# A change to a kernel

A Trainium2 kernel in raw Bass. Each change is traced through the code before it is run; then its result is given, and at the end why.

## The inputs

From the reference program:

~~~python
kernel_name = 'mk_adaln_d1_jaxref_r8_c7fc19'
~~~

The reference program's inputs, by name, type and shape:

~~~text
L0_attn_x: float32 [8, 512, 256]
L0_attn_Wq: float32 [256, 256]
L0_attn_bq: float32 [256]
L0_attn_Wk: float32 [256, 256]
L0_attn_bk: float32 [256]
L0_attn_Wv: float32 [256, 256]
L0_attn_bv: float32 [256]
L0_attn_Wbeta: float32 [256, 2]
L0_attn_bbeta: float32 [2]
L0_attn_Walpha: float32 [256, 2]
L0_attn_balpha: float32 [2]
L0_ffn_router_w: float32 [32, 256]
L0_ffn_gate_w: float32 [32, 96, 256]
L0_ffn_up_w: float32 [32, 96, 256]
L0_ffn_down_w: float32 [32, 256, 96]
L0_c: float32 [8, 256]
L0_wmod: float32 [256, 1536]
~~~

## The kernel

This version passes the check below. Parts that the changes do not touch are left out, as marked.

~~~python
from contextlib import ExitStack
import concourse.bass as bass
from concourse import mybir
F32 = mybir.dt.float32
BF16 = mybir.dt.bfloat16
I32 = mybir.dt.int32
U32 = mybir.dt.uint32
ALU = mybir.AluOpType
ACT = mybir.ActivationFunctionType
AX = mybir.AxisListType.X
P = 128
TOP_K = 4
SLOTS = 8
TAIL = 4
# ... lines 15 to 19 left out
class Chain:
    def __init__(self, eng, sem, per):
        self.eng, self.sem, self.per = eng, sem, per
    def begin(self, round_):
        self.base, self.n = round_ * self.per, 0
    def done(self, ins):
        ins.then_inc(self.sem, 1)
        self.n += 1
    def reached(self):
        return self.sem, self.base + self.n
    def wait(self):
        self.eng.wait_ge(*self.reached())
    def then(self, ins):
        self.done(ins)
        self.wait()
    def end(self):
        assert self.n == self.per, (self.n, self.per)
def build(nc, x, wqk, wv, wab, bqk, bv, bab, cT, wmod, rw, gu, dw, out):
    NB, T, D = x.shape
    E = rw.shape[2]
    I = dw.shape[0]
    KT = D // P
    NC = T // P
    H = D // P
    NU = NC * H
    NT = NB * NC
# ... lines 46 to 50 left out
    NMOD = 5
# ... lines 52 to 54 left out
    mod_rows = nc.dram_tensor("mod_rows", [NB, NMOD * D], F32).ap()
    ctx = ExitStack()
    with ctx:
        def sb(name, shape, dt=F32, c=ctx):
            return c.enter_context(nc.sbuf_tensor(name, shape, dt))
        def sem(name):
            return ctx.enter_context(nc.semaphore(name))
        bank = [ctx.enter_context(nc.psum_tensor(f"bank{i}", [P, 512], F32)) for i in range(8)]
        x_all = sb("x_all", [P, NT, D])
# ... lines 64 to 78 left out
        mod_b = sb("mod_b", [P, NB, 4 * D])
# ... lines 80 to 92 left out
        def sa(name, shape, dt=F32):
            return sb(name, shape, dt, phase_a)
# ... lines 95 to 97 left out
        bqk_sb = sa("bqk_sb", [P, 4])
        bv8 = sa("bv8", [NB, D])
        bab_sb = sa("bab_sb", [P, 4])
        cT_sb = sa("cT_sb", [P, KT, NB])
        c_act = sa("c_act", [P, 2, KT, NB])
        rw_sb = sa("rw_sb", [P, KT, E])
        mod8 = sa("mod8", [NB, NMOD, D])
# ... lines 105 to 123 left out
        xn2 = sa("xn2", [P, NC, D])
# ... lines 125 to 138 left out
        stats2 = sa("stats2", [P, NC, 6])
        mv2 = sa("mv2", [P, NC, 2])
# ... lines 141 to 146 stand in the diff
        idx8 = sa("idx8", [P, NC, 8], U32)
        idxf = sa("idxf", [P, NC, TOP_K])
# ... lines 149 to 172 left out
        wmod_sb = rows[:, :, :, :, :].rearrange("p a c k f -> p (a c k f)")[:, 0:KT * 6 * D]\
            .rearrange("p (k f) -> p k f", k=KT)
# ... lines 175 to 191 stand in the diff
        dve_h2 = sem("dve_h2")
        dve_pos = sem("dve_pos")
        dve_pre = sem("dve_pre")
        dve_scalars = sem("dve_scalars")
        dve_stats2 = sem("dve_stats2")
        dve_table = sem("dve_table")
# ... lines 198 to 209 stand in the diff
        h2_ready = sem("h2_ready")
        hT_ready = sem("hT_ready")
# ... lines 212 to 219 left out
        loaded = sem("loaded")
        logits_done = sem("logits_done")
# ... lines 222 to 234 stand in the diff
        pool_made = sem("pool_made")
        pos_done = sem("pos_done")
        qk_done = sem("qk_done")
        qk_evac = sem("qk_evac")
# ... lines 239 to 244 stand in the diff
        skw_ready = sem("skw_ready")
        slots_ready = sem("slots_ready")
# ... lines 247 to 249 left out
        table_stored = sem("table_stored")
        to_end_ready = sem("to_end_ready")
# ... lines 252 to 262 stand in the diff
        ye_done = sem("ye_done")
        ye_ready = sem("ye_ready")
# ... lines 265 to 268 left out
        g_loaded = [sem(f"g_loaded{i}") for i in range(TAIL)]
        out_stored = [sem(f"out_stored{i}") for i in range(TAIL)]
# ... lines 271 to 278 left out
        def wait(eng, sem_, value):
            if not (isinstance(value, int) and value <= 0):
                eng.wait_ge(sem_, value)
        def wait_apart(eng, reached, *waits):
            waits = [(sem_, value if isinstance(value, int) else eng.to_reg(value)) for sem_, value in waits]
            eng.wait_ge(*reached)
            for sem_, value in waits:
                wait(eng, sem_, value)
        v_bank = [bank[i] for i in (4, 0, 1, 4)]
        def unit(u):
            return slice((u % 4) * P, (u % 4 + 1) * P)
# ... lines 290 to 315 stand in the diff
                                 x[b].rearrange("(c p) f -> p c f", p=P)).then_inc(x_loaded, 16)
                sp.wait_ge(x1_done, NC * NB)
                sp.wait_ge(hT_ready, NB + 1)
                sp.dma_start(gu_sb[:, :, :], gu).then_inc(weights_loaded, 16)
                sp.wait_ge(h2_ready, NB)
                sp.dma_start(dw_sb, dw).then_inc(weights_loaded, 16)
                sp.wait_ge(table_ready, 1)
                with nc.allow_non_contiguous_dma(reason="a small table is turned over"):
                    sp.dma_start(table_dram.rearrange("j p -> p j"), table_i[:, :, :].rearrange("p a g -> p (a g)"))\
                        .then_inc(table_stored, 16)
                sp.wait_ge(table_stored, 16)
                rows_and_experts = table_dram[0:2 * NG, :]
                sp.dma_start(table_row[:, :, :, :].rearrange("o a g p -> o (a g p)"),
                             rows_and_experts.rearrange("(o j) p -> o (j p)", o=1)).then_inc(table_loaded, 16)
                sp.dma_start(repeated[:, :], table_dram[2 * NG:3 * NG, :].rearrange("(o j) p -> o (j p)", o=1)
                             .broadcast_to([P, NG * P])).then_inc(table_loaded, 16)
            @block.gpsimd
            def _(pool):
# ... lines 334 to 348 left out
                pool.tensor_copy(iota_e[:, :], iota_i[:, :]).then_inc(constants, 1)
# ... lines 350 to 356 left out
                def step(s, j, par, f, a, r):
# ... lines 358 to 362 left out
                    if r:
                        wait_apart(pool, (pool_made, 9), (slots_ready, s - 1), (rows_copied, s - 1))
                        for c in range(NC):
                            for k in range(TOP_K):
                                u = c * TOP_K + k
                                pool.indirect_dma_start(
                                    out=routed, out_offset=bass.IndirectOffsetOnAxis(ap=slot_u[:, par, u:u + 1], axis=0),
                                    in_=rows[:, par, c, k, :], in_offset=None).then_inc(scattered[par], 16)
                steps(pool, step)
                for par in range(2):
                    pool.wait_ge(scattered[par], 16 + 16 * NC * TOP_K * NB // 2)
# ... lines 374 to 380 stand in the diff
                    act.activation(ln[:, :], value_in[:, :], ACT.Ln).then_inc(ln_done, 1)
                    act.wait_ge(ln_done, round_ + 1)
                    act.activation(y[:, :], ln[:, :], ACT.Exp, scale=-0.5).then_inc(exp_done, 1)
                def modulate(b, at):
                    act.wait_ge(xnT_done, b + 1)
                    for kt in range(KT):
                        ins = act.activation(hT[:, kt, :], bank[kt][:, :], ACT.Identity,
                                             scale=scaleT[:, kt, bass.ds(at, 1)], bias=shiftT[:, kt, bass.ds(at, 1)])
                    ins.then_inc(hT_ready, 1)
                def projected(s, par, g):
                    act.wait_ge(qk_done, 4 * s + g + 1)
                    dst = (kT if g < H else qT)[:, par, g % H, :]
                    at = (g + H) % 4
                    act.activation(dst, bank[2 + g % 2][:, :], ACT.Identity, bias=bqk_sb[:, at:at + 1])\
                        .then_inc(qk_evac, 1)
                def copy_rows(par, tiles):
                    for c in tiles:
                        ins = act.activation(rows[:, par, c, 1:TOP_K, 0:D],
                                             rows[:, par, c, 0:1, 0:D].broadcast_to([P, TOP_K - 1, D]), ACT.Copy)
                    return ins
# ... lines 401 to 416 stand in the diff
                        act.wait_ge(norms_in, s + 1)
# ... lines 418 to 421 left out
                    if r:
                        for kt in range(KT):
                            act.wait_ge(h2T_done, KT * (s - 2) + kt + 1)
                            act.activation(h2T[:, kt, :], bank[4][:, :], ACT.Copy).then_inc(h2T_evac, 1)
# ... lines 426 to 445 left out
                    if f:
# ... lines 447 to 451 left out
                        for u in range(NU):
                            ins = act.activation(decay[:, u, :], bank[2 + u // 4][:, unit(u)], ACT.Exp, bias=ncla[:, u:u + 1])
                        ins.then_inc(decay_done, 1)
                        if a:
                            act.wait_ge(x1_done, NC * s)
                        for q in range(2):
                            ins = act.activation(cdecay[:, 4 * q:4 * q + 4, :].rearrange("p a b -> p (a b)"),
# ... lines 459 to 479 stand in the diff
                    for kt in range(KT):
# ... lines 481 to 487 stand in the diff
                        pe.wait_ge(qk_evac, 4 * s)
# ... lines 489 to 493 left out
                def y_and_delta(s, par, c):
# ... lines 495 to 497 left out
                    wait(pe, x1_done, t - 1)
# ... lines 499 to 518 left out
                def project(s, g):
                    if g == 0:
                        wait(pe, cdecay_done, s)
                    if g >= 2:
                        pe.wait_ge(qk_evac, 4 * s + g - 1)
                    at = (g + H) % 4
                    for kt in range(KT):
                        ins = pe.matmul(bank[2 + g % 2][:, :], wqk_sb[:, kt, at * P:(at + 1) * P], hT[:, kt, :],
                                        start=kt == 0, stop=kt == KT - 1)
                    ins.then_inc(qk_done, 1)
                def h2_transpose(s, par, kt):
                    if kt == 0:
                        pe.wait_ge(h2_ready, s - 1)
                        pe.wait_ge(base_ready, s - 1)
                    else:
                        pe.wait_ge(h2T_evac, KT * (s - 2) + kt)
                    for c in range(NC):
                        ins = pe.transpose(bank[4][:, c * P:(c + 1) * P],
# ... lines 537 to 542 stand in the diff
                        if r:
                            pe.wait_ge(base_ready, s - 1)
                        for c in range(NC):
                            if c == NC - 1:
                                pe.wait_ge(v_evac, NC * s + 1)
                            for kt in range(KT):
                                ins = pe.matmul(v_bank[c][:, 0:D + 4], hT[:, kt, c * P:(c + 1) * P], wvb[:, par, kt, :],
                                                start=kt == 0, stop=kt == KT - 1)
# ... lines 551 to 563 stand in the diff
                                  lnout[:, :, 0:H], start=True, stop=True)
# ... lines 565 to 587 left out
                    if r:
                        pe.wait_ge(h2T_evac, KT * (s - 1))
# ... lines 590 to 618 left out
            @block.vector
            def _(dve):
                before = Chain(dve, dve_before, 2 * NC + 4)
                after = Chain(dve, dve_after, NC + 3)
# ... lines 623 to 629 stand in the diff
                    ch.then(dve.scalar_tensor_tensor(out=t[:, :], in0=y[:, :], scalar=-0.5, in1=y[:, :],
                                                     op0=ALU.mult, op1=ALU.mult))
                    ch.then(dve.tensor_tensor(t[:, :], t[:, :], x[:, :], ALU.mult))
                    ch.then(dve.scalar_tensor_tensor(out=y[:, :], in0=t[:, :], scalar=1.5, in1=y[:, :],
                                                     op0=ALU.add, op1=ALU.mult))
                def input_stats(b, at, keys):
                    ch = before
                    ch.begin(b)
                    wait_apart(dve, (constants, 1), (x_loaded, 16 * at + 16))
# ... lines 639 to 641 left out
                    wait_apart(dve, (constants, 1), ch.reached())
                    for c in range(NC):
                        ch.done(dve.bn_aggr(mv[:, c, :], stats[:, c, :]))
                    ch.wait()
# ... lines 646 to 651 left out
                def input_rsqrt(b):
                    dve.wait_ge(norms_exp, b + 1)
                    newton(before, rs_in, rs_y, rs_t)
                    before.end()
                def normalise_input(b, at):
                    for c in range(NC):
                        ins = dve.tensor_scalar(xn[:, c:c + 1, :], x_all[:, bass.ds(NC * at + c, 1), :],
                                                mv[:, c, 0:1], rs_y[:, c:c + 1], ALU.subtract, ALU.mult)
                    ins.then_inc(xn_ready, 1)
# ... lines 661 to 665 left out
                dve.tensor_scalar(c_act[:, 0, :, :], c_act[:, 0, :, :], 1.0, None, ALU.add).then_inc(c_silu, 1)
                dve.wait_ge(c_silu, 1)
                dve.reciprocal(c_act[:, 1, :, :], c_act[:, 0, :, :]).then_inc(c_silu, 1)
                dve.wait_ge(c_silu, 2)
                dve.tensor_tensor(c_act[:, 1, :, :], c_act[:, 1, :, :], cT_sb[:, :, :], ALU.mult).then_inc(c_silu, 1)
                dve.memset(mask[:, NC, :], 0.0).then_inc(c_silu, 1)
                dve.wait_ge(constants, 1)
                pre.begin(0)
# ... lines 674 to 697 stand in the diff
                    dve.wait_ge(scores_done, t + 1)
# ... lines 699 to 701 left out
                    wait(dve, y_done, t - 1)
                    for h in range(H):
                        u = c * H + h
                        ins = dve.scalar_tensor_tensor(
# ... lines 706 to 708 left out
                def update(s, c):
# ... lines 710 to 712 left out
                    if c < NC - 1:
                        wait(dve, state_ready, (NC - 1) * (s - 1) + c)
                        for h in range(H):
# ... lines 716 to 719 left out
                            else:
                                ins = dve.scalar_tensor_tensor(
# ... lines 722 to 725 left out
                    dve.tensor_tensor(xt, y[:, 0:D].rearrange("p (a f) -> p a f", a=1), xt, ALU.add)\
                        .then_inc(x1_done, 1)
                def step(s, j, par, f, a, r):
                    if r:
                        ch = after
                        ch.begin(s - 2)
                        wait_apart(dve, (constants, 1), (dve_stats2, NC * (s - 1)))
                        for c in range(NC):
                            ch.done(dve.bn_aggr(mv2[:, c, :], stats2[:, c, :]))
                        ch.wait()
                        dve.tensor_scalar(rs2_in[:, :], mv2[:, :, 1], LN_EPS, None, ALU.add).then_inc(after_in, 1)
                    if f:
                        zc.begin(s)
                        for c in range(NC):
                            dve.wait_ge(v_done, NC * s + c + 1)
                            dve.tensor_tensor(v_sb[:, par, c:c + 1, :], v_bank[c][:, 0:D].rearrange("p (a f) -> p a f", a=1),
                                              mod_b[:, bass.ds(s, 1), D:2 * D], ALU.add)
                            dve.tensor_tensor(zt[:, c, :], v_bank[c][:, D:D + 4], bab_sb[:, :], ALU.add)\
                                .then_inc(v_evac, 1)
                        dve.wait_ge(v_evac, NC * (s + 1))
# ... lines 746 to 751 stand in the diff
                        dve.wait_ge(ez_ready, s + 1)
                        zc.then(dve.tensor_scalar(lnin[:, :, :], ez[:, :, :], 1.0, None, ALU.add))
# ... lines 754 to 768 stand in the diff
                        dve.wait_ge(cdecay_done, s)
                        dve.tensor_tensor(
                            qsT[:, :, P:T].rearrange("p h (c t) -> p h c t", t=P),
                            qT[:, 1 - par, :, P:T].rearrange("p h (c t) -> p h c t", t=P),
                            cdecay[:, H:NU, :].rearrange("p (c h) t -> p h c t", h=H), ALU.mult).then_inc(qs_ready, 1)
                    if f:
                        dve.wait_ge(la_ready, s + 1)
                        zc.done(dve.scalar_tensor_tensor(out=beta[:, :, :], in0=zt[:, :, H:4], scalar=0.0,
                                                         in1=lnout[:, :, H:4], op0=ALU.max, op1=ALU.add))
                        dve.wait_ge(clas_done, s + 1)
                        dve.tensor_scalar(ncla[:, :], bank[4][:, 0:NU], -1.0, None, ALU.mult).then_inc(ncla_ready, 1)
                        dve.wait_ge(ncla_ready, s + 1)
# ... lines 781 to 787 stand in the diff
                        dve.wait_ge(scattered[par], 16 + 16 * NC * TOP_K * (j - 1))
                        dve.tensor_tensor(rows[:, par, :, 0, 0:D], xn2[:, :, :],
                                          mod_b[:, bass.ds(s - 2, 1), 3 * D:4 * D].broadcast_to([P, NC, D]),
                                          ALU.add).then_inc(h2_ready, 1)
                        h2c.end()
# ... lines 793 to 800 left out
                    if f:
                        input_rsqrt(s + 1)
                        zc.done(dve.tensor_tensor(s_attn[:, :], beta[:, :, :].rearrange("p a b -> p (a b)"),
                                                  rs_y[:, NC:NR], ALU.mult))
                        zc.wait()
# ... lines 806 to 811 stand in the diff
                            .then_inc(logits_read, 1)
                    if f:
                        normalise_input(s + 1, (s + 1) % NB)
                    if r:
                        top_experts(s, par)
# ... lines 817 to 832 stand in the diff
                    ch.begin(0)
                    dve.wait_ge(base_ready, NB + 1)
                    ch.then(dve.tensor_tensor(counts[:, :], base[:, :], region0[:, :], ALU.subtract))
                    ch.then(dve.tensor_scalar(counts_i[:, :], counts[:, :], float(P - 1), None, ALU.add))
                    ch.done(dve.tensor_scalar(last_at[:, :], counts[:, :], float(P), 0.0, ALU.subtract, ALU.max))
                    ch.then(dve.tensor_scalar(blocks_i[:, :], counts_i[:, :], P.bit_length() - 1, None, ALU.logical_shift_right))
                    ch.done(dve.tensor_tensor(last_step[:, 0:E - 1], last_at[:, 1:E], last_at[:, 0:E - 1], ALU.subtract))
# ... lines 840 to 847 left out
                    dve.tensor_reduce(expert[:, :], passed[:, :, :], AX, ALU.add).then_inc(expert_ready, 1)
                    ch.then(dve.tensor_reduce(first[:, :], starts[:, :, :], AX, ALU.max))
                    dve.wait_ge(expert_ready, 1)
# ... lines 851 to 854 left out
                    dve.tensor_scalar(start[:, :], start[:, :], last_at[:, 0:1], None, ALU.add).then_inc(expert_ready, 1)
                    ch.then(dve.tensor_scalar(first[:, :], first[:, :], float(P), None, ALU.mult))
                    dve.wait_ge(expert_ready, 2)
                    ch.then(dve.tensor_tensor(start[:, :], start[:, :], first[:, :], ALU.min))
                    ch.done(dve.tensor_tensor(table[:, 2, :], first[:, :], start[:, :], ALU.subtract))
                    dve.tensor_scalar(table[:, 1, :], expert[:, :], float(E - 1), None, ALU.min).then_inc(expert_ready, 1)
                    ch.then(dve.scalar_tensor_tensor(out=table[:, 0, :], in0=expert[:, :], scalar=float(REGION),
                                                     in1=start[:, :], op0=ALU.mult, op1=ALU.add))
                    dve.wait_ge(expert_ready, 3)
# ... lines 864 to 868 left out
                def top_experts(s, par):
                    ch = topc
                    ch.begin(s - 2)
                    wait_apart(dve, (constants, 1), (logits_read, s - 1))
                    for c in range(NC):
                        ch.done(dve.max(top8[:, c, :], logits[:, c, :]))
                    wait_apart(dve, (constants, 1), ch.reached())
                    dve.tensor_tensor(etop[:, :, :], top8[:, :, 0:TOP_K],
                                      top8[:, :, 0:1].broadcast_to([P, NC, TOP_K]), ALU.subtract).then_inc(etop_ready, 1)
                    for c in range(NC):
                        ch.done(dve.max_index(idx8[:, c, :], top8[:, c, :], logits[:, c, :]))
                    ch.wait()
# ... lines 881 to 918 left out
        gb_sb = se("gb_sb", [P, NB, D])
# ... lines 920 to 922 left out
        gate = se("gate", [P, 2, I])
# ... lines 924 to 926 left out
        yk = se("yk", [P, TAIL, TOP_K * D])
        ysum = se("ysum", [P, TAIL, 2 * D])
        ysum2 = se("ysum2", [P, TAIL, D])
        res = se("res", [P, TAIL, D])
        def block_steps(eng, body, which=None, lag=0):
            flat = table_row[:, :, :, :].rearrange("o a g p -> o (a g p)")
            def entries(i, back, count):
                if which is None:
                    return None
                _, values = nc.values_load_multi_w_load_instructions(
# ... lines 937 to 952 left out
        with nc.Block() as block:
            @block.sync
            def _(sp):
                def load(i, j, q, found):
                    if not has(i, 0):
                        return
                    wait(sp, ye_ready, i - SLOTS + 1)
                    sp.dma_start(xe[:, q, :], routed[bass.ds(found(q, 0), P), :]).then_inc(xe_loaded[q], 16)
                block_steps(sp, load, which=0)
                sp.dma_start(gb_sb[:, :, :], mod_rows[:, 4 * D:5 * D].partition_broadcast(P)).then_inc(gb_loaded, 16)
            @block.gpsimd
            def _(pool):
                def store(i, j, q, found):
                    if not has(i, 0):
                        return
                    wait_apart(pool, (bidx_ready, 2), (ye_ready, i + 1))
                    pool.indirect_dma_start(
                        out=weighted, out_offset=bass.IndirectOffsetOnAxis(ap=dest[:, q:q + 1].bitcast(U32), axis=0),
                        in_=ye[:, q, :], in_offset=None, bounds_check=N * TOP_K - 1, oob_is_err=False)\
                        .then_inc(y_stored[q], 16)
                block_steps(pool, store)
            @block.vector
            def _(dve):
                dve.wait_ge(table_ready, 2)
                def step(i, j, q, found):
                    p1, p2 = (q - 1) % 2, q % 2
                    if has(i, 0):
                        dve.wait_ge(xeT_done, i + 1)
                        wait(dve, gu_done, i - 1)
                        dve.tensor_copy(xeT[:, q % 2, :, :].rearrange("p k t -> p (k t)"), bank[q % 2][:, 0:D])\
                            .then_inc(xeT_evac, 1)
                        if not (isinstance(j, int) and j == 0):
                            dve.wait_ge(y_stored[q], 16 * j)
                        dve.tensor_scalar(dest[:, q:q + 1], xe[:, q, D + 1:D + 2].bitcast(I32), skip_id[:, bass.ds(i, 1)],
                                          None, ALU.add).then_inc(dest_ready, 1)
                    if has(i, 1):
                        dve.wait_ge(silu_done, i)
                        wait(dve, hhT_done, i - 2)
                        dve.tensor_tensor(hh[:, p1, :], bank[2 + p1][:, I:2 * I], gate[:, p1, :], ALU.mult)\
                            .then_inc(hh_ready, 1)
                    if has(i, 2):
                        dve.wait_ge(hhT_done, i - 1)
                        wait(dve, ye_done, i - 3)
                        dve.tensor_copy(hhT[:, p2, :], bank[4 + p2][0:I, 0:P]).then_inc(hhT_evac, 1)
                block_steps(dve, step)
            @block.scalar
            def _(act):
                def step(i, j, q, found):
                    p1 = (q - 1) % 2
                    if has(i, 1):
                        act.wait_ge(gu_done, i)
                        wait(act, hh_ready, i - 2)
                        act.activation(gate[:, p1, :], bank[2 + p1][:, 0:I], ACT.Silu).then_inc(silu_done, 1)
                    if has(i, 3):
                        q3 = (q - 3) % SLOTS
                        act.wait_ge(ye_done, i - 2)
                        act.wait_ge(dest_ready, i - 2)
                        act.activation(ye[:, q3, :], bank[6 + p1][:, 0:D], ACT.Copy, scale=xe[:, q3, D:D + 1])\
                            .then_inc(ye_ready, 1)
                block_steps(act, step)
            @block.tensor
            def _(pe):
                pe.wait_ge(weights_loaded, 16 * 2)
                def step(i, j, q, found):
                    p0, p1 = q % 2, (q - 1) % 2
                    if has(i, 0):
                        pe.wait_ge(xe_loaded[q], 16 * (j + 1))
                        wait(pe, xeT_evac, i - 1)
# ... lines 1021 to 1023 left out
                    if has(i, 1):
                        pe.wait_ge(xeT_evac, i)
                        wait(pe, hh_ready, i - 2)
# ... lines 1027 to 1031 left out
                    if has(i, 2):
                        pe.wait_ge(hh_ready, i - 1)
                        wait(pe, hhT_evac, i - 3)
                        pe.transpose(bank[4 + p0][0:I, 0:P], hh[:, p0, :], ident[:, :]).then_inc(hhT_done, 1)
                    if has(i, 3):
                        pe.wait_ge(hhT_evac, i - 2)
                        wait(pe, ye_ready, i - 4)
# ... lines 1039 to 1042 left out
        with nc.Block() as block:
            @block.sync
            def _(sp):
                for q in range(SLOTS):
                    sp.wait_ge(y_stored[q], 16 * NBLK // SLOTS)
# ... lines 1048 to 1053 stand in the diff
                    load(0, c)
# ... lines 1055 to 1085 stand in the diff
                with act.Fori(0, NB) as j:
                    for c in range(NC):
                        act.wait_ge(out_ready, NC * j + c + 1)
                        act.dma_start(flat[bass.ds((NC * j + c) * P, P), :], res[:, c, :]).then_inc(out_stored[c], 16)
                for c in range(NC):
                    act.wait_ge(out_stored[c], 16 * NB)
        phase_b.close()
    return nc
def kernel(L0_attn_x, L0_attn_Wq, L0_attn_bq, L0_attn_Wk, L0_attn_bk, L0_attn_Wv, L0_attn_bv, L0_attn_Wbeta,
# ... lines 1095 to 1102 left out
    D = L0_attn_x.shape[2]
    E, I, _ = L0_ffn_gate_w.shape
# ... lines 1105 to 1127 left out
~~~

## The check

Each version is built for the chip and then run in the instruction-level simulator with its race detector on. The run must end, and the outputs must be finite and agree with the reference within bounds. A version can fail by a data race, a semaphore race, a deadlock, NaN or inf, wrong values, a read of memory that it has not written, or a refusal by the build. The simulator fills memory that was never written with NaN and refuses most reads of bytes that still belong to an earlier tile.

## Change 1, to the kernel above

~~~diff
--- before.py
+++ after.py
@@ -141,6 +141,7 @@
         ksum = sa("ksum", [P, NU])
         NR = NC + NU
         rs_in, rs_ln, rs_y, rs_t = (sa(n, [P, NR]) for n in ("rs_in", "rs_ln", "rs_y", "rs_t"))
+        neg_mean = sa("neg_mean", [P, NC])
         rs2_in, rs2_ln, rs2_y, rs2_t = (sa(n, [P, NC]) for n in ("rs2_in", "rs2_ln", "rs2_y", "rs2_t"))
         logits = sa("logits", [P, NC, E])
         top8 = sa("top8", [P, NC, 8])
@@ -175,17 +176,21 @@
         after_exp = sem("after_exp")
         after_in = sem("after_in")
         after_ln = sem("after_ln")
+        after_scaled = sem("after_scaled")
         attn_ready = sem("attn_ready")
         base_ready = sem("base_ready")
         bidx_ready = sem("bidx_ready")
         c_exp = sem("c_exp")
+        c_loaded = sem("c_loaded")
         c_silu = sem("c_silu")
         cdecay_done = sem("cdecay_done")
         claB_done = sem("claB_done")
         clas_done = sem("clas_done")
+        cols_mm = sem("cols_mm")
         cols_ready = sem("cols_ready")
         constants = sem("constants")
         decay_done = sem("decay_done")
+        dest_ready = sem("dest_ready")
         diff_ready = sem("diff_ready")
         dve_after = sem("dve_after")
         dve_before = sem("dve_before")
@@ -198,12 +203,12 @@
         dve_top = sem("dve_top")
         etop_exp = sem("etop_exp")
         etop_ready = sem("etop_ready")
+        expert_ready = sem("expert_ready")
         ez_ready = sem("ez_ready")
-        expert_ready = sem("expert_ready")
+        first_sum = sem("first_sum")
+        gate_rows_ready = sem("gate_rows_ready")
+        gated = sem("gated")
         gb_loaded = sem("gb_loaded")
-        dest_ready = sem("dest_ready")
-        first_sum = sem("first_sum")
-        gated = sem("gated")
         gu_done = sem("gu_done")
         h2T_done = sem("h2T_done")
         h2T_evac = sem("h2T_evac")
@@ -222,13 +227,15 @@
         logits_read = sem("logits_read")
         mask_ready = sem("mask_ready")
         masked = sem("masked")
-        mod_mm = sem("mod_mm")
+        mod_first = sem("mod_first")
         mod_spread = sem("mod_spread")
+        mod_spread2 = sem("mod_spread2")
         mod_stored = sem("mod_stored")
         ncla_ready = sem("ncla_ready")
         norms_exp = sem("norms_exp")
         norms_in = sem("norms_in")
         norms_ln = sem("norms_ln")
+        other_sum = sem("other_sum")
         out_ready = sem("out_ready")
         pads_ready = sem("pads_ready")
         pads_stored = sem("pads_stored")
@@ -239,6 +246,7 @@
         qs_ready = sem("qs_ready")
         rows8_ready = sem("rows8_ready")
         rows_copied = sem("rows_copied")
+        rows_mm = sem("rows_mm")
         scores_done = sem("scores_done")
         second_sum = sem("second_sum")
         silu_done = sem("silu_done")
@@ -252,11 +260,13 @@
         v_done = sem("v_done")
         v_evac = sem("v_evac")
         weights_loaded = sem("weights_loaded")
+        wmod_loaded = sem("wmod_loaded")
         wvb_ready = sem("wvb_ready")
         x1_done = sem("x1_done")
         x_loaded = sem("x_loaded")
         xeT_done = sem("xeT_done")
         xeT_evac = sem("xeT_evac")
+        xn2_ready = sem("xn2_ready")
         xnT_done = sem("xnT_done")
         xn_ready = sem("xn_ready")
         y_done = sem("y_done")
@@ -290,26 +300,31 @@
         with nc.Block() as block:
             @block.sync
             def _(sp):
-                sp.dma_start(cT_sb[:, :, :], cT).then_inc(loaded, 16)
-                sp.dma_start(wmod_sb, wmod).then_inc(loaded, 16)
+                sp.dma_start(cT_sb[:, :, :], cT).then_inc(c_loaded, 16)
+                sp.dma_start(x_all[:, 0:NC, :], x[0].rearrange("(c p) f -> p c f", p=P)).then_inc(x_loaded, 16)
+                sp.dma_start(wmod_sb, wmod).then_inc(wmod_loaded, 16)
+                sp.dma_start(bqk_sb[:, :], bqk).then_inc(loaded, 16)
                 sp.dma_start(bv8[:, :], bv.broadcast_to([NB, D])).then_inc(loaded, 16)
-                sp.dma_start(x_all[:, 0:NC, :], x[0].rearrange("(c p) f -> p c f", p=P)).then_inc(x_loaded, 16)
                 sp.dma_start(wqk_sb[:, :, :], wqk).then_inc(loaded, 16)
                 sp.dma_start(wv_sb[:, :, :], wv).then_inc(loaded, 16)
                 for par in range(2):
                     sp.dma_start(wvb[:, par, :, D:D + 4], wab).then_inc(loaded, 16)
-                sp.dma_start(bqk_sb[:, :], bqk).then_inc(loaded, 16)
                 sp.dma_start(bab_sb[:, :], bab.broadcast_to([P, 4])).then_inc(loaded, 16)
                 sp.dma_start(rw_sb[:, :, :], rw).then_inc(loaded, 16)
+                sp.wait_ge(x_loaded, 16)
+                sp.dma_start(x_all[:, NC:2 * NC, :], x[1].rearrange("(c p) f -> p c f", p=P)).then_inc(x_loaded, 16)
+                sp.wait_ge(gate_rows_ready, 1)
+                sp.dma_start(mod_rows[:, 0:2 * D], mod8[:, 0:2, :].rearrange("p a b -> p (a b)")).then_inc(mod_stored, 16)
+                sp.wait_ge(mod_stored, 16)
+                sp.dma_start(mod_b[:, 0:1, 0:2 * D], mod_rows[0:1, 0:2 * D].partition_broadcast(P)).then_inc(mod_first, 16)
+                sp.dma_start(mod_b[:, 1:NB, 0:2 * D], mod_rows[1:NB, 0:2 * D].partition_broadcast(P)).then_inc(mod_spread, 16)
+                sp.wait_ge(rows8_ready, 1)
+                sp.dma_start(mod_rows[:, 2 * D:5 * D], mod8[:, 2:5, :].rearrange("p a b -> p (a b)")).then_inc(mod_stored, 16)
+                sp.wait_ge(mod_stored, 32)
+                sp.dma_start(mod_b[:, :, 2 * D:4 * D], mod_rows[:, 2 * D:4 * D].partition_broadcast(P)).then_inc(mod_spread2, 16)
                 sp.wait_ge(pads_ready, 2)
                 sp.dma_start(routed[0:TRASH, :].rearrange("(e r) f -> r e f", r=REGION)[0:P],
                              pad_rows[:, :].unsqueeze(1).broadcast_to([P, E, ROW])).then_inc(pads_stored, 16)
-                sp.wait_ge(x_loaded, 16)
-                sp.dma_start(x_all[:, NC:2 * NC, :], x[1].rearrange("(c p) f -> p c f", p=P)).then_inc(x_loaded, 16)
-                sp.wait_ge(rows8_ready, 1)
-                sp.dma_start(mod_rows, mod8[:, :, :].rearrange("p a b -> p (a b)")).then_inc(mod_stored, 16)
-                sp.wait_ge(mod_stored, 16)
-                sp.dma_start(mod_b[:, :, :], mod_rows[:, 0:4 * D].partition_broadcast(P)).then_inc(mod_spread, 16)
                 for b in range(2, NB):
                     sp.wait_ge(x_loaded, 16 * b)
                     sp.dma_start(x_all[:, b * NC:(b + 1) * NC, :],
@@ -374,7 +389,7 @@
             @block.scalar
             def _(act):
                 act.preload_act_table_set("natural_log_exp_and_others")
-                act.wait_ge(loaded, 16 * 10)
+                act.wait_ge(c_loaded, 16)
                 act.activation(c_act[:, 0, :, :], cT_sb[:, :, :], ACT.Exp, scale=-1.0).then_inc(c_exp, 1)
                 def rsqrt_start(value_in, ln, y, ready, ln_done, exp_done, round_):
                     act.wait_ge(ready, round_ + 1)
@@ -401,16 +416,29 @@
                 rsqrt_start(rs_in, rs_ln, rs_y, norms_in, norms_ln, norms_exp, 0)
                 act.wait_ge(cols_ready, 2)
                 modulate(0, 0)
+                act.wait_ge(loaded, 16 * 8)
                 def step(s, j, par, f, a, r):
                     if r:
                         rsqrt_start(rs2_in, rs2_ln, rs2_y, after_in, after_ln, after_exp, s - 2)
                     if f:
+                        if not a:
+                            projected(s, par, 0)
+                            projected(s, par, 1)
                         act.wait_ge(z_ready, s + 1)
                         act.activation(ez[:, :, :], zz[:, :, :], ACT.Exp, scale=-1.0).then_inc(ez_ready, 1)
-                        projected(s, par, 0)
+                        if a:
+                            projected(s, par, 0)
+                    if r:
+                        act.wait_ge(after_scaled, s - 1)
+                        for c in range(NC):
+                            ins = act.activation(xn2[:, c:c + 1, :], x_all[:, bass.ds(NC * (s - 2) + c, 1), :], ACT.Identity,
+                                                 scale=rs2_y[:, c:c + 1], bias=neg_mean[:, c:c + 1])
+                        ins.then_inc(xn2_ready, 1)
+                    if f:
                         act.wait_ge(lnin_ready, s + 1)
                         act.activation(lnout[:, :, :], lnin[:, :, :], ACT.Ln).then_inc(la_ready, 1)
-                        projected(s, par, 1)
+                        if a:
+                            projected(s, par, 1)
                         act.wait_ge(diff_ready, s + 1)
                         act.activation(to_end[:, :], end_diff[:, :], ACT.Exp).then_inc(to_end_ready, 1)
                         act.wait_ge(kTk_done, s + 1)
@@ -459,21 +487,9 @@
                                                  bank[2 + q][:, :], ACT.Exp)
                         ins.then_inc(cdecay_done, 1)
                 steps(act, step)
+                act.preload_act_table(ACT.Silu)
             @block.tensor
             def _(pe):
-                pe.wait_ge(constants, 1)
-                pe.wait_ge(c_silu, 3)
-                for i in range(3):
-                    for kt in range(KT):
-                        pe.matmul(bank[i][0:NB, :], c_act[:, 1, kt, :], wmod_sb[:, kt, i * 512:(i + 1) * 512],
-                                  start=kt == 0, stop=kt == KT - 1)
-                for i in range(4):
-                    for kt in range(KT):
-                        ins = pe.matmul(bank[3][:, i * NB:(i + 1) * NB], wmod_sb[:, kt, i * P:(i + 1) * P],
-                                        c_act[:, 1, kt, :], start=kt == 0, stop=kt == KT - 1)
-                ins.then_inc(mod_mm, 1)
-                pe.wait_ge(rows8_ready, 1)
-                pe.wait_ge(cols_ready, 2)
                 def transpose_input(b):
                     pe.wait_ge(xn_ready, b + 1)
                     wait(pe, kw_done, b)
@@ -481,7 +497,21 @@
                         for c in range(NC):
                             ins = pe.transpose(bank[kt][:, c * P:(c + 1) * P], xn[:, c, kt * P:(kt + 1) * P], ident[:, :])
                     ins.then_inc(xnT_done, 1)
-                transpose_input(0)
+                pe.wait_ge(constants, 1)
+                pe.wait_ge(c_silu, 3)
+                pe.wait_ge(wmod_loaded, 16)
+                for i in range(4):
+                    for kt in range(KT):
+                        ins = pe.matmul(bank[3][:, i * NB:(i + 1) * NB], wmod_sb[:, kt, i * P:(i + 1) * P],
+                                        c_act[:, 1, kt, :], start=kt == 0, stop=kt == KT - 1)
+                ins.then_inc(cols_mm, 1)
+                for i, (at, n) in enumerate(((2 * D, D), (3 * D, 2 * D), (5 * D, D))):
+                    for kt in range(KT):
+                        ins = pe.matmul(bank[4 + i][0:NB, 0:n], c_act[:, 1, kt, :], wmod_sb[:, kt, at:at + n],
+                                        start=kt == 0, stop=kt == KT - 1)
+                    ins.then_inc(rows_mm, 1)
+                    if i == 0:
+                        transpose_input(0)
                 def scores(s, par, c):
                     wait(pe, attn_ready, NC * (s - 1) + c)
                     if c == 0:
@@ -537,6 +567,12 @@
                                            rows[:, par, c, 0, kt * P:(kt + 1) * P], ident[:, :])
                     ins.then_inc(h2T_done, 1)
                 def step(s, j, par, f, a, r):
+                    if f and not a:
+                        pe.wait_ge(hT_ready, 1)
+                        pe.wait_ge(loaded, 16 * 8)
+                        project(s, 0)
+                        project(s, 1)
+                        pe.wait_ge(rows8_ready, 1)
                     if f:
                         pe.wait_ge(hT_ready, s + 1)
                         pe.wait_ge(wvb_ready, s + 1)
@@ -551,13 +587,14 @@
                             ins.then_inc(v_done, 1)
                     if a:
                         scores(s, par, 0)
-                    if f:
+                    if f and a:
                         project(s, 0)
                     if a:
                         y_and_delta(s, par, 0)
                         scores(s, par, 1)
-                    if f:
+                    if f and a:
                         project(s, 1)
+                    if f:
                         pe.wait_ge(la_ready, s + 1)
                         pe.wait_ge(v_evac, NC * (s + 1))
                         pe.matmul(bank[4][:, 0:NU].rearrange("p (a b) -> p a b", b=H), tri_incl[:, :],
@@ -623,7 +660,7 @@
                 stats2_chain = Chain(dve, dve_stats2, NC)
                 pre = Chain(dve, dve_pre, 10)
                 zc = Chain(dve, dve_scalars, 5)
-                h2c = Chain(dve, dve_h2, NC + 1)
+                h2c = Chain(dve, dve_h2, 1)
                 topc = Chain(dve, dve_top, 2 * NC + 2)
                 posc = Chain(dve, dve_pos, 8)
                 def newton(ch, x, y, t):
@@ -674,24 +711,28 @@
                 pre.done(dve.tensor_scalar(region0[:, :], iota_e[:, :], float(REGION), None, ALU.mult))
                 dve.tensor_scalar(base[:, :], iota_e[:, :], float(REGION), None, ALU.mult).then_inc(base_ready, 1)
                 input_stats(0, 0, False)
-                dve.wait_ge(mod_mm, 1)
+                dve.wait_ge(cols_mm, 1)
                 cols = bank[3][:, 0:4 * NB].rearrange("p (i k b) -> p i k b", i=2, b=NB)
                 dve.tensor_copy(shiftT[:, :, :], cols[:, 0, :, :]).then_inc(cols_ready, 1)
                 dve.tensor_scalar(scaleT[:, :, :], cols[:, 1, :, :], 1.0, None, ALU.add).then_inc(cols_ready, 1)
-                for i, (g, at) in enumerate(((bank[1][0:NB, 0:D], 0), (bank[2][0:NB, D:2 * D], 4))):
+                input_rsqrt(0)
+                normalise_input(0, 0)
+                def gate(i, g, at):
                     pre.then(dve.tensor_scalar(gate8[:, i, 0, :], g, -1.0, None, ALU.mult))
                     pre.done(dve.scalar_tensor_tensor(out=gate8[:, i, 0, :], in0=g, scalar=0.25, in1=gate8[:, i, 0, :],
                                                       op0=ALU.max, op1=ALU.max))
                     pre.then(dve.tensor_scalar(gate8[:, i, 1, :], g, 0.0, 2.0, ALU.is_ge, ALU.mult))
                     pre.then(dve.scalar_tensor_tensor(out=mod8[:, at, :], in0=gate8[:, i, 1, :], scalar=-1.0,
                                                       in1=gate8[:, i, 0, :], op0=ALU.add, op1=ALU.mult))
-                pre.done(dve.tensor_tensor(mod8[:, 1, :], mod8[:, 0, :], bv8[:, :], ALU.mult))
-                pre.done(dve.tensor_scalar(mod8[:, 2, :], bank[2][0:NB, 0:D], 1.0, None, ALU.add))
-                pre.wait()
-                dve.tensor_copy(mod8[:, 3, :], bank[1][0:NB, D:2 * D]).then_inc(rows8_ready, 1)
-                input_rsqrt(0)
-                normalise_input(0, 0)
-                dve.wait_ge(mod_spread, 16)
+                dve.wait_ge(rows_mm, 1)
+                gate(0, bank[4][0:NB, 0:D], 0)
+                dve.wait_ge(loaded, 16 * 8)
+                dve.tensor_tensor(mod8[:, 1, :], mod8[:, 0, :], bv8[:, :], ALU.mult).then_inc(gate_rows_ready, 1)
+                dve.wait_ge(rows_mm, 3)
+                gate(1, bank[6][0:NB, 0:D], 4)
+                pre.then(dve.tensor_scalar(mod8[:, 2, :], bank[5][0:NB, D:2 * D], 1.0, None, ALU.add))
+                dve.tensor_copy(mod8[:, 3, :], bank[5][0:NB, 0:D]).then_inc(rows8_ready, 1)
+                dve.wait_ge(mod_first, 16)
                 gate_weights(0, 0, 0)
                 def attend(s, c):
                     t = NC * (s - 1) + c
@@ -746,6 +787,12 @@
                         zc.done(dve.tensor_copy(zz[:, :, 0:H], zt[:, :, 0:H]))
                         dve.scalar_tensor_tensor(out=zz[:, :, H:4], in0=zt[:, :, H:4], scalar=-1.0, in1=zt[:, :, H:4],
                                                  op0=ALU.mult, op1=ALU.max).then_inc(z_ready, 1)
+                    if r:
+                        dve.wait_ge(after_exp, s - 1)
+                        newton(after, rs2_in, rs2_y, rs2_t)
+                        after.end()
+                        dve.scalar_tensor_tensor(out=neg_mean[:, :], in0=mv2[:, :, 0], scalar=-1.0, in1=rs2_y[:, :],
+                                                 op0=ALU.mult, op1=ALU.mult).then_inc(after_scaled, 1)
                     if a:
                         attend(s, 0)
                     if f:
@@ -754,15 +801,6 @@
                         zc.then(dve.reciprocal(lnin[:, :, 0:H], lnin[:, :, 0:H]))
                         dve.tensor_scalar(lnin[:, :, 0:H], lnin[:, :, 0:H], ALPHA_EPS, None, ALU.add)\
                             .then_inc(lnin_ready, 1)
-                    if r:
-                        dve.wait_ge(after_exp, s - 1)
-                        newton(after, rs2_in, rs2_y, rs2_t)
-                        after.end()
-                        h2c.begin(s - 2)
-                        for c in range(NC):
-                            h2c.done(dve.tensor_scalar(xn2[:, c:c + 1, :], x_all[:, bass.ds(NC * (s - 2) + c, 1), :],
-                                                       mv2[:, c, 0:1], rs2_y[:, c:c + 1],
-                                                       ALU.subtract, ALU.mult))
                     if a:
                         update(s, 0)
                         attend(s, 1)
@@ -781,7 +819,9 @@
                         dve.tensor_tensor(end_diff[:, :], bank[4][:, NU:2 * NU], ncla[:, :], ALU.add)\
                             .then_inc(diff_ready, 1)
                     if r:
-                        h2c.wait()
+                        h2c.begin(s - 2)
+                        dve.wait_ge(xn2_ready, s - 1)
+                        dve.wait_ge(mod_spread2, 16)
                         h2c.then(dve.tensor_tensor(xn2[:, :, :], xn2[:, :, :],
                                                    mod_b[:, bass.ds(s - 2, 1), 2 * D:3 * D].broadcast_to([P, NC, D]),
                                                    ALU.mult))
@@ -806,6 +846,8 @@
                         dve.wait_ge(to_end_ready, s + 1)
                         dve.tensor_tensor(s_kw[:, :], s_attn[:, :], to_end[:, :], ALU.mult).then_inc(skw_ready, 1)
                         zc.end()
+                    if a:
+                        stats_after(s, range(NC - 1))
                     if r:
                         dve.wait_ge(logits_done, s - 1)
                         dve.tensor_copy(logits[:, :, :].rearrange("p a b -> p (a b)"), bank[4][:, 0:NC * E])\
@@ -817,16 +859,22 @@
                     if a:
                         update(s, 3)
                     if f:
+                        if not a:
+                            dve.wait_ge(mod_spread, 16)
                         gate_weights(s + 1, (s + 1) % NB, 1 - par)
                     if r:
                         places(s, par)
                     if a:
-                        ch = stats2_chain
+                        stats_after(s, (NC - 1,))
+                def stats_after(s, tiles):
+                    ch = stats2_chain
+                    if 0 in tiles:
                         ch.begin(s - 1)
-                        wait_apart(dve, (constants, 1), (x1_done, NC * s))
-                        for c in range(NC):
-                            ch.done(dve.bn_stats(stats2[:, c, :], x_all[:, bass.ds(NC * (s - 1) + c, 1), :]
-                                                 .rearrange("p a f -> p (a f)")))
+                    wait_apart(dve, (constants, 1), (x1_done, NC * (s - 1) + tiles[-1] + 1))
+                    for c in tiles:
+                        ch.done(dve.bn_stats(stats2[:, c, :], x_all[:, bass.ds(NC * (s - 1) + c, 1), :]
+                                             .rearrange("p a f -> p (a f)")))
+                    if NC - 1 in tiles:
                         ch.end()
                 def block_table():
                     ch = Chain(dve, dve_table, 19)
@@ -1048,6 +1096,7 @@
                 def load(j, c):
                     if not isinstance(j, int):
                         sp.wait_ge(first_sum, NC * j + c - TAIL + 1)
+                        sp.wait_ge(other_sum, NC * j + c - TAIL + 1)
                     sp.dma_start(yk[:, c, :], weighted[bass.ds((NC * j + c) * P * TOP_K, P * TOP_K), :]
                                  .rearrange("(p k) f -> p (k f)", k=TOP_K)).then_inc(g_loaded[c], 16)
                 for c in range(NC):
@@ -1055,31 +1104,48 @@
                 with sp.Fori(1, NB) as j:
                     for c in range(NC):
                         load(j, c)
+            @block.gpsimd
+            def _(pool):
+                def combine(j, c):
+                    t = NC * j + c
+                    pool.wait_ge(g_loaded[c], 16 * j + 16)
+                    if not isinstance(j, int):
+                        pool.wait_ge(second_sum, t - TAIL + 1)
+                    pool.tensor_tensor(ysum[:, c, 0:D], yk[:, c, 0:D], yk[:, c, D:2 * D], ALU.add).then_inc(first_sum, 1)
+                for c in range(NC):
+                    combine(0, c)
+                with pool.Fori(1, NB) as j:
+                    for c in range(NC):
+                        combine(j, c)
             @block.vector
             def _(dve):
                 dve.wait_ge(gb_loaded, 16)
-                def combine(j, c):
-                    t = NC * j + c
-                    if not isinstance(j, int):
-                        dve.wait_ge(second_sum, t - TAIL + 1)
-                        dve.wait_ge(out_stored[c], 16 * j)
-                    dve.wait_ge(g_loaded[c], 16 * j + 16)
-                    dve.tensor_tensor(ysum[:, c, :], yk[:, c, 0:2 * D], yk[:, c, 2 * D:4 * D], ALU.add)\
-                        .then_inc(first_sum, 1)
-                    dve.wait_ge(first_sum, t + 1)
-                    dve.tensor_tensor(ysum2[:, c, :], ysum[:, c, 0:D], ysum[:, c, D:2 * D], ALU.add)\
-                        .then_inc(second_sum, 1)
-                    dve.wait_ge(second_sum, t + 1)
-                    dve.tensor_tensor(res[:, c:c + 1, :], ysum2[:, c:c + 1, :], gb_sb[:, bass.ds(j, 1), :], ALU.mult)\
-                        .then_inc(gated, 1)
-                    dve.wait_ge(gated, t + 1)
-                    dve.tensor_tensor(res[:, c:c + 1, :], res[:, c:c + 1, :], x_all[:, bass.ds(t, 1), :], ALU.add)\
-                        .then_inc(out_ready, 1)
-                for c in range(NC):
-                    combine(0, c)
+                def combine(j):
+                    for c0 in range(0, NC, 2):
+                        for c in (c0, c0 + 1):
+                            dve.wait_ge(g_loaded[c], 16 * j + 16)
+                            dve.tensor_tensor(ysum[:, c, D:2 * D], yk[:, c, 2 * D:3 * D], yk[:, c, 3 * D:4 * D], ALU.add)\
+                                .then_inc(other_sum, 1)
+                        for c in (c0, c0 + 1):
+                            t = NC * j + c
+                            dve.wait_ge(first_sum, t + 1)
+                            dve.wait_ge(other_sum, t + 1)
+                            dve.tensor_tensor(ysum2[:, c, :], ysum[:, c, 0:D], ysum[:, c, D:2 * D], ALU.add)\
+                                .then_inc(second_sum, 1)
+                        for c in (c0, c0 + 1):
+                            dve.wait_ge(second_sum, NC * j + c + 1)
+                            if not isinstance(j, int):
+                                dve.wait_ge(out_stored[c], 16 * j)
+                            dve.tensor_tensor(res[:, c:c + 1, :], ysum2[:, c:c + 1, :], gb_sb[:, bass.ds(j, 1), :], ALU.mult)\
+                                .then_inc(gated, 1)
+                        for c in (c0, c0 + 1):
+                            t = NC * j + c
+                            dve.wait_ge(gated, t + 1)
+                            dve.tensor_tensor(res[:, c:c + 1, :], res[:, c:c + 1, :], x_all[:, bass.ds(t, 1), :], ALU.add)\
+                                .then_inc(out_ready, 1)
+                combine(0)
                 with dve.Fori(1, NB) as j:
-                    for c in range(NC):
-                        combine(j, c)
+                    combine(j)
             @block.scalar
             def _(act):
                 flat = out.rearrange("b t f -> (b t) f")
~~~

### Trace

1. Hunks in order.
- `neg_mean` [P, NC] is added, 16 bytes per partition.
- New semaphores: `after_scaled`, `c_loaded`, `cols_mm`, `rows_mm`, `gate_rows_ready`, `mod_first`, `mod_spread2`, `other_sum`, `wmod_loaded`, `xn2_ready`. `mod_mm` goes; `dest_ready` and others only move.
- SP: loads are reordered, `loaded` is split, the `mod_rows`/`mod_b` traffic is cut into pieces, and the pads store moves later.
- ACT: waits for `c_loaded`, later `loaded` 128; step 0 projects early; ACT now writes `xn2`; a Silu preload follows.
- PE: prologue matmuls move to banks 3, 4, 5 and 6; `transpose_input(0)` goes between them; step 0 projects before v.
- DVE: `h2c` has 1 count; prologue reordered; `neg_mean` added; `stats_after` split 3 + 1.
- Tail: `combine` is split between Pool and DVE, and the load waits for both sums.

2. Is `16 * 8` right for `loaded`? The DMAs now are bqk, bv8, wqk, wv, two wab, bab and rw: 8, total 128. The old ten less cT and wmod is also 8. Every printed wait asks for the full total, so no partial count is trusted; the Trainium skill's DMA page says only the full count means that all data landed. cT is covered for ACT by `c_loaded`, and PE waits `wmod_loaded`. DVE reads cT_sb for the silu product; lines 661 to 665, which hold its wait, are left out, and `c_exp` there would carry the order.

3. Modulation rows, with D = 256 and KT = 2 (old slices of 512 held two D blocks). Old bank 1 held columns 2D:4D and bank 2 held 4D:6D. New bank 4 holds 2D:3D (gate, `mod8` row 0), bank 5 holds 3D:5D with `[0:D]` shift to row 3 and `[D:2D]` scale to row 2, and bank 6 holds 5D:6D to row 4. Same mapping. The widest output is 512 fp32, one bank.

4. Bank order in the prologue. DVE reads bank 3 after `cols_mm` 1 and bank 4 after `rows_mm` 1, while PE works on banks 0, 1, 5 and 6. DVE reads 5 and 6 only after `rows_mm` 3. In step 0, does `project(0, 1)` write bank 3 before DVE finished with it? PE waits `hT_ready` 1, which follows ACT's `cols_ready` 2, both reads of bank 3. v then writes banks 4, 0, 1, 4: `pe.wait_ge(rows8_ready, 1)` closes bank 4, and `hT_ready` closes 0 and 1.

5. Prologue cycle? PE: cols, rows 1, then `xn_ready` 1. DVE: stats, `cols_mm`, `cols_ready`, `norms_exp`, normalise, and only then `rows_mm` 1. ACT gives `norms_exp` from `norms_in`, needing no PE work beyond the modulation start. PE transposes, then finishes `rows_mm` 3, and DVE goes on. No cycle.

6. `pre` chain: region0 1, two gates of 4, row 2 one: 10, against a declared 10. The old code made 11 and passed, so no `end` tests it; with round 0 the base is 0, so the waits count properly. Row 0 is waited by `pre.then` before row 1 reads it; `gate_rows_ready` rides on row 1. Rows 4 and 2 are waited before the copy that raises `rows8_ready`. SP's read of rows 0:2 is disjoint from the later writes of 2, 3 and 4.

7. `mod_b`. Batch 0, columns 0:2D is covered by `mod_first` before `gate_weights(0, 0, 0)`. Batches 1 on are covered by `dve.wait_ge(mod_spread, 16)` in step 0 before `gate_weights(1, ...)`; v evacuation at s = 1 comes later on DVE. Columns 2D:4D are first read at s = 2 after `mod_spread2`. The `mod_rows` reads follow `mod_stored` 16 and 32; the second store touches columns 2D:5D only, and is issued after 16 was seen, so the increments do not mix.

8. `wmod_sb` aliases `rows`. Does someone write `rows` before PE has read the weights? `rows8_ready` still comes after `rows_mm` 3, so a waiter on it is safe; the visible writes occur at s >= 2. Pool lines 350 to 356 are left out, and nothing is concluded from them.

9. Step 0 of ACT: `projected(0, par, 0)` and `1` wait for `qk_done` 1 and 2, raised by PE before v. `project` with g below 2 waits no `qk_evac`. The order 0, 1, 2, 3 of evacuations stays, so `4 * s + g + 1` holds. bqk is covered by ACT's `loaded` 128, wqk by PE's own.

10. `xn2` on ACT, s = 2: DVE raises `after_scaled` to 1 after newton (`after`: 4 + 3 = NC + 3) and `neg_mean = -mean * rs`. ACT computes x*rs - mean*rs, the old value. Its ACTIVATE takes [P,1] pointers for scale and bias, as the ScalarE page of the Trainium skill allows. DVE waits `xn2_ready` 1 before the in-place multiply. At s = 3, may ACT overwrite `xn2` under the older read? DVE's `h2_ready` add stands earlier on its FIFO than `after_scaled` 2, with newton waits between. `neg_mean` is rewritten at s = 3 after DVE saw `xn2_ready` 1. At s = NB + 1 the count NB is still reached.

11. Does the new ACT wait close a cycle? In a middle step ACT does rsqrt, ez, projected 0, then `after_scaled`. DVE reaches `after_scaled` from v, z and `after_exp`, all ahead. PE's `project(s, 0)` follows `scores(s, par, 0)`, whose `attn_ready` wait is `NC * (s - 1)`, from the prior step. DVE's `attend(s, 0)` comes later. No cycle.

12. `h2c`: one `then`, per 1, base s - 2; `end` agrees.

13. `stats_after`: first call waits x1_done `NC*(s-1)+3`, second `NC*s`; chain 3 + 1 = 4. At s = 1: 3 and 4. Would DVE wait on its own later update(s, 2)? The printed order shows update 0 and attend 1 before, update 3 after; updates 1 and 2 are not printed. Between `top_experts` and `update(s, 3)` no line is missing, and between the new call and there only the logits copy, normalise and top_experts stand, so update 2 can only sit in lines 793 to 800, before the call. The next `bn_aggr` waits all four.

14. Tail, t = 4j + c. Load at j = 1, c = 0 waits `first_sum` 1 and `other_sum` 1: tile 0 fully read. Last, j = NB-1, c = 3, waits 4*NB - 4: the previous user of slot 3. Pool rewrites `ysum[:, c, 0:D]` only after `second_sum` t - 3. DVE's half is ordered by its own `second_sum` wait, which covers its earlier read. `res` waits `out_stored[c]` 16j. Pairs run 0,1 then 2,3, so `second_sum`, `gated` and `out_ready` keep tile order; each dependent read waits its own count. Pool's operands are all SBUF, and DVE's waits on Pool have no return edge within a tile. The old sum is regrouped only as (0+1)+(2+3), a rounding difference.

15. `act.preload_act_table(ACT.Silu)` follows the last phase A activation. Its definition is not visible; the sibling `preload_act_table_set` is in the passing code. It touches no tensor. SBUF grows by 16 bytes.

16. No fault follows from the printed lines. The riskiest access is `xn2` passing between ACT and DVE; `after_scaled` and `dve.wait_ge(xn2_ready, s - 1)` close it both ways. Left-out Pool writes into `rows` and the preload call remain the uncertainty. The forecast is that the version passes.

Verdict before the run: it passes the check (chance of passing: 86 in 100).

### Result

The version passed the check.

## Why change 1 passed

A near version deadlocked:

~~~text
DeadlockException: Deadlock detected!
simulate(): machine quiescent with 30 timeline(s) still parked — deadlock:
  core 0 I-1411: parked on SemWait { wait: SyncWait { sync_type: semaphore, id: 110, ant_name: Some("cdecay_done"), wait_mode: sem_ge_imm, wait_value: Some(9), wait_reg: None }, receive_overhead_ns: 29 }
  core 0 I-2479: parked on SemWait { wait: SyncWait { sync_type: semaphore, id: 150, ant_name: Some("logits_done"), wait_mode: sem_ge_imm, wait_value: Some(8), wait_reg: None }, receive_overhead_ns: 7 }
[cut]
~~~

From that version to this one:

~~~diff
--- before.py
+++ after.py
@@ -568,5 +568,5 @@
                     ins.then_inc(h2T_done, 1)
                 def step(s, j, par, f, a, r):
-                    if not a:
+                    if f and not a:
                         pe.wait_ge(hT_ready, 1)
                         pe.wait_ge(loaded, 16 * 8)
~~~

The place that could most easily break is the new early block in PE's `step`, which must run only at s = 0. `a` is false there, but also in the closing step, where only `r` holds. `if f and not a:` excludes that step.

The near version had `if not a:`, the only differing line. Its message fits s = 9, the closing step with NB = 8 (NB inferred from both waits). PE enters `project(s, 0)`, where `wait(pe, cdecay_done, s)` asks for 9. ACT increments `cdecay_done` once per step, under `if f:`, so s = 0 to 7 give 8. The ninth never comes.

The other wait printed, `logits_done` 8, is DVE's `dve.wait_ge(logits_done, s - 1)` at s = 9. PE is stuck ahead of its router work for that step. The message does not name engines; the match to these lines is likely, since both values give the same s.

The deciding rule comes from the code: a wait may run only in a step for which its producer does reach the count asked. The old code called `project` only under `if f:`.

On a chip. No chip run of this version is shown, and a pass in the simulator leaves that open.

The trace in hindsight. The forecast was right, but no step tested the PE guard in the closing step: step 9 took only s = 0 and step 11 "a middle step". Step 10 did reach s = NB + 1, for `xn2` only. Step 4 is false in "while PE works on banks 0, 1, 5 and 6": while DVE reads bank 3 after `cols_mm`, PE may also be writing bank 4, which `rows_mm` closes only later; the banks differ, so no conflict follows. Step 10's "the old value" holds only up to rounding: the old code rounded `x - mean` before the product, and the new one rounds `-mean * rs` and then does one scale-and-add. The counts of 128 (step 2), 10 and 11 (step 6), and 4 * NB - 4 (step 14) recount correctly. Steps 2, 8 and 13 touch left-out lines; step 15 guesses that the preload touches no tensor. The pass settles those doubts for the simulator only.

To carry over. When a pipelined step gains a special case for its first trip, evaluate the guard in the draining trips too, and compare each wait inside with the final count its producer can reach.
